# A change to a kernel

A Trainium2 kernel in Tile for eight cores. Each change is traced through the code before it is run; then its result is given, and at the end why.

## The inputs

From the reference program:

~~~python
kernel_name = 'mk_adj_preln_d1_adj_r2_a94aad'
_drawn_inputs = setup_float32
def setup_float32(seed: int=0):
    np.random.seed(seed)
    _w = jnp.asarray
    def _rec_inputs():
        import jax
        import jax.numpy as jnp
        _gk = jax.random.key(0)
        x = 7.22e-05 + 1 * jax.random.normal(jax.random.fold_in(_gk, 1), (8, 1024, 512), jnp.float32)
        _a = jax.random.bernoulli(jax.random.fold_in(_gk, 2), 0.015625, (8, 1024, 1024))
        _a = jnp.logical_or(_a, jnp.swapaxes(_a, -1, -2))
        _a = jnp.logical_or(_a, jnp.eye(1024, dtype=bool))
        _af = _a.astype(jnp.float32)
        _af = _af * jax.random.uniform(jax.random.fold_in(_gk, 3), (8, 1024, 1024), jnp.float32, 0.05, 4.42607)
        adj = _af
        return (x, adj)
    x, adj = _rec_inputs()
    def _L0_gnn_setup():
        import jax, jax.numpy as jnp
        import numpy as np
        NUM_HEADS = 16
        key = jax.random.key(0)
        ks = jax.random.split(key, 7)
        B, N, D = (16, 256, 512)
        return {'x': jax.random.normal(ks[0], (B, N, D), dtype=jnp.float32), 'spatial_encoding': jax.random.normal(ks[1], (B, N, N), dtype=jnp.float32), 'edge_encoding': jax.random.normal(ks[2], (B, N, N), dtype=jnp.float32), 'Wq': jax.random.normal(ks[3], (D, D), dtype=jnp.float32) * D ** (-0.5), 'Wk': jax.random.normal(ks[4], (D, D), dtype=jnp.float32) * D ** (-0.5), 'Wv': jax.random.normal(ks[5], (D, D), dtype=jnp.float32) * D ** (-0.5), 'Wo': jax.random.normal(ks[6], (D, D), dtype=jnp.float32) * D ** (-0.5)}
    _L0_gnn_all = _L0_gnn_setup()
    _L0_gnn_in = {k: v for k, v in _L0_gnn_all.items() if k in ('Wq', 'Wk', 'Wv', 'Wo')}
    del _L0_gnn_all
    return {'x': x, 'adj': adj, 'L0_gnn_Wq': _L0_gnn_in['Wq'], 'L0_gnn_Wk': _L0_gnn_in['Wk'], 'L0_gnn_Wv': _L0_gnn_in['Wv'], 'L0_gnn_Wo': _L0_gnn_in['Wo']}
def setup_float32(seed=0):
    import zlib
    import numpy as np
    out = dict(_drawn_inputs(seed))
    spreads = {}
    factors = {'L0_gnn_Wq': 3.331, 'L0_gnn_Wk': 3.282}
    for name, (base, spread) in spreads.items():
        noise = np.random.default_rng([zlib.crc32(name.encode()), seed]).standard_normal(out[name].shape)
        drawn = base * np.exp(spread * noise) if base else spread * noise
        out[name] = jnp.asarray(drawn.astype(out[name].dtype))
    for name, factor in factors.items():
        out[name] = (out[name] * factor).astype(out[name].dtype)
    return out
def setup_inputs():
    return {k: jnp.asarray(v).astype(jnp.bfloat16) for k, v in setup_float32(0).items()}
~~~

## The kernel

This version passes the check below.

~~~python
from concourse import mybir
import concourse.bass as bass
import concourse.masks as masks
BF = mybir.dt.bfloat16
F32 = mybir.dt.float32
ACTF = mybir.ActivationFunctionType
ALU = mybir.AluOpType
AX = mybir.AxisListType
N, D, H, HD = 1024, 512, 16, 32
NT = N // 128
KT = D // 128
HG = 4
NC2 = 512
SCALE = D ** -0.5
EPS = 1e-5
def input_shard_spec():
    ax = ("core_a", "core_b", "hbm")
    return {"x": (ax, None, None), "adj": (ax, None, None)}
def kernel(tc, ins, outs):
    nc = tc.nc
    x, adj = ins["x"], ins["adj"]
    out = outs[0]
    with (
        tc.sbuf_pool(name="const", bufs=1) as cp,
        tc.sbuf_pool(name="work", bufs=2) as wp,
        tc.sbuf_pool(name="pp", bufs=10) as pp,
        tc.psum_pool(name="ps_s", bufs=2) as ps_s,
        tc.psum_pool(name="ps_a", bufs=1) as ps_a,
        tc.psum_pool(name="ps_m", bufs=2) as ps_m,
    ):
        setup = tc.sbuf_pool(name="setup", bufs=1)
        sp = setup.__enter__()
        ident = cp.tile([128, 128], BF, name="ident")
        masks.make_identity(nc, ident[:])
        ones = cp.tile([128, 32], BF, name="ones")
        nc.vector.memset(ones[:], 1.0)
        xs = cp.tile([128, NT, D], BF, name="xs")
        xr = x[0].rearrange("(t p) d -> p t d", p=128)
        for i in range(4):
            nc.sync.dma_start(out=xs[:, 2 * i:2 * i + 2, :], in_=xr[:, 2 * i:2 * i + 2, :])
        wraw = {}
        for nm in ("Wq", "Wk", "Wv", "Wo"):
            w = sp.tile([128, KT, D], BF, name="raw" + nm)
            wr = ins["L0_gnn_" + nm][:, :].rearrange("(t p) d -> p t d", p=128)
            nc.scalar.dma_start(out=w[:], in_=wr)
            wraw[nm] = w
        adjs = sp.tile([128, NT, N], BF, name="adjs")
        ar = adj[0].rearrange("(t p) m -> p t m", p=128)
        for i in range(4):
            nc.sync.dma_start(out=adjs[:, 2 * i:2 * i + 2, :], in_=ar[:, 2 * i:2 * i + 2, :])
        st = cp.tile([128, NT, 6], F32, name="st")
        mv = cp.tile([128, NT, 2], F32, name="mv")
        for t in range(NT):
            nc.vector.bn_stats(st[:, t, :], xs[:, t, :])
            nc.vector.bn_aggr(mv[:, t, :], st[:, t, :])
        ve = cp.tile([128, NT], F32, name="ve")
        nc.vector.tensor_scalar(ve[:], mv[:, :, 1], EPS, None, op0=ALU.add)
        sd = cp.tile([128, NT], F32, name="sd")
        nc.scalar.activation(sd[:], ve[:], ACTF.Sqrt)
        rs = cp.tile([128, NT], F32, name="rs")
        nc.vector.reciprocal(rs[:], sd[:])
        hT = cp.tile([128, KT, N], BF, name="hT")
        hn = sp.tile([128, NT, D], BF, name="hn")
        for t in range(NT):
            nc.vector.tensor_scalar(hn[:, t, :], xs[:, t, :], mv[:, t, 0:1], rs[:, t:t + 1],
                                    op0=ALU.subtract, op1=ALU.mult)
        wT = {}
        def trans_w(nm):
            wt = cp.tile([128, KT, D], BF, name="T" + nm)
            for kt in range(KT):
                p = ps_m.tile([128, 512], BF, name="misc")
                for ot in range(KT):
                    nc.tensor.transpose(p[:, ot * 128:(ot + 1) * 128],
                                        wraw[nm][:, ot, kt * 128:(kt + 1) * 128], ident[:])
                nc.scalar.copy(wt[:, kt, :], p[:])
            wT[nm] = wt
        trans_w("Wq")
        trans_w("Wk")
        for kt in range(KT):
            for hf in range(2):
                p = ps_m.tile([128, 512], BF, name="misc")
                for j in range(4):
                    t = hf * 4 + j
                    nc.tensor.transpose(p[:, j * 128:(j + 1) * 128],
                                        hn[:, t, kt * 128:(kt + 1) * 128], ident[:])
                nc.vector.tensor_scalar(hT[:, kt, hf * 512:(hf + 1) * 512], p[:], 0.0, None, op0=ALU.max)
        qT = [cp.tile([128, N], BF, name=f"qT{g}") for g in range(HG)]
        kT = [cp.tile([128, N], BF, name=f"kT{g}") for g in range(HG)]
        V = [cp.tile([128, D], BF, name=f"V{t}") for t in range(NT)]
        def proj_qk(dst, nm, g, hf):
            p = ps_m.tile([128, 512], F32, name="misc")
            for kt in range(KT):
                nc.tensor.matmul(p[:], wT[nm][:, kt, g * 128:(g + 1) * 128],
                                 hT[:, kt, hf * 512:(hf + 1) * 512], start=kt == 0, stop=kt == KT - 1)
            nc.vector.tensor_copy(dst[g][:, hf * 512:(hf + 1) * 512], p[:])
        def proj_v(t):
            p = ps_m.tile([128, 512], F32, name="misc")
            for kt in range(KT):
                nc.tensor.matmul(p[:], hT[:, kt, t * 128:(t + 1) * 128], wT["Wv"][:, kt, :],
                                 start=kt == 0, stop=kt == KT - 1)
            nc.vector.tensor_copy(V[t][:], p[:])
        ET = [cp.tile([128, N], BF, name=f"ET{t}") for t in range(NT)]
        def make_E(mt):
            p = ps_m.tile([128, N], BF, name="misc")
            for t in range(NT):
                nc.tensor.transpose(p[:, t * 128:(t + 1) * 128], adjs[:, t, mt * 128:(mt + 1) * 128], ident[:])
            nc.scalar.activation(ET[mt][:], p[:], ACTF.Exp, scale=2.0)
        for hf in range(2):
            proj_qk(kT, "Wk", 0, hf)
            proj_qk(qT, "Wq", 0, hf)
        trans_w("Wv")
        for t in range(NT):
            make_E(t)
            proj_v(t)
        y = cp.tile([128, NT, D], BF, name="y")
        for c in range(N // NC2):
            oT = []
            for g in range(HG):
                if c == 0 and g + 1 < HG:
                    for hf in range(2):
                        proj_qk(kT, "Wk", g + 1, hf)
                        proj_qk(qT, "Wq", g + 1, hf)
                if c == 0 and g == 0:
                    trans_w("Wo")
                po = ps_a.tile([128, NC2], F32, name="po")
                pd = ps_a.tile([128, NC2], F32, name="pd")
                for mt in range(NT):
                    for hp in range(2):
                        ps = ps_s.tile([128, 2, NC2], F32, name="s")
                        for j in range(2):
                            h = hp * 2 + j
                            nc.tensor.matmul(ps[:, j, :], kT[g][h * 32:(h + 1) * 32, mt * 128:(mt + 1) * 128],
                                             qT[g][h * 32:(h + 1) * 32, c * NC2:(c + 1) * NC2],
                                             start=True, stop=True)
                        P = pp.tile([128, 2, NC2], BF, name="P")
                        nc.scalar.activation(P[:], ps[:], ACTF.Exp, scale=SCALE)
                        eb = ET[mt][:, c * NC2:(c + 1) * NC2].unsqueeze(1).to_broadcast([128, 2, NC2])
                        P2 = P
                        eng = nc.gpsimd if (mt % 3 == 2 and hp == 1) else nc.vector
                        eng.tensor_tensor(P2[:], P[:], eb, op=ALU.mult)
                        for j in range(2):
                            h = hp * 2 + j
                            nc.tensor.matmul(po[h * 32:(h + 1) * 32, :],
                                             V[mt][:, (g * 4 + h) * 32:(g * 4 + h + 1) * 32],
                                             P2[:, j, :], start=mt == 0, stop=mt == NT - 1)
                        for j in range(2):
                            h = hp * 2 + j
                            nc.tensor.matmul(pd[h * 32:(h + 1) * 32, :], ones[:], P2[:, j, :],
                                             start=mt == 0, stop=mt == NT - 1)
                rec = wp.tile([128, NC2], F32, name="rec")
                nc.vector.reciprocal(rec[:], pd[:])
                o = wp.tile([128, NC2], BF, name=f"o{g}")
                nc.vector.tensor_tensor(o[:], po[:], rec[:], op=ALU.mult)
                oT.append(o)
            for s in range(NC2 // 128):
                t = c * (NC2 // 128) + s
                p = ps_m.tile([128, 512], F32, name="misc")
                for g in range(HG):
                    nc.tensor.matmul(p[:], oT[g][:, s * 128:(s + 1) * 128], wT["Wo"][:, g, :],
                                     start=g == 0, stop=g == HG - 1)
                nc.vector.tensor_tensor(y[:, t, :], p[:], xs[:, t, :], op=ALU.add)
        setup.__exit__(None, None, None)
        gat = tc.sbuf_pool(name="gat", bufs=1, reuse_waits="tile")
        gp = gat.__enter__()
        every = gp.tile([128, 8, NT, D], BF, name="every")
        with tc.collective(replica_groups=[list(range(8))], shared_outs=[every[:]], sems=1) as cc:
            (recv,) = cc.sems
            inc = cc.remote_dma_broadcast_einops(every[:], y[:], remote_sem=recv, repeat="R p t d -> S p R t d")
            cc.wait_inc(recv, inc, acquire=[every[:]])
        for r in range(8):
            nc.sync.dma_start(out=out[r].rearrange("(t p) d -> p t d", p=128), in_=every[:, r])
        gat.__exit__(None, None, None)
~~~

## The check

Each version is built for the chip and then run in the instruction-level simulator with its race detector on. The run must end, and the outputs must be finite and agree with the reference within bounds. A version can fail by a data race, a semaphore race, a deadlock, NaN or inf, wrong values, a read of memory that it has not written, or a refusal by the build. The simulator fills memory that was never written with NaN and refuses most reads of bytes that still belong to an earlier tile. Tile gives a tile its slot at its first write; tiles of one tag take their slots in the order in which the code first writes them, while other ready work may be reordered; a deadlock over slots is found when the kernel is built. The race detector takes semaphore waits and drains, with what follows from them, as order. Queue order serves between TensorE's matmuls and transposes, except in the row-tile case below; on another engine it does not order a compute instruction's write after an earlier compute instruction's read, whatever the distance. It also counts as data races, when nothing orders them, two engines on one PSUM bank and 32-partition quadrant, reads included; two matmuls from different row tiles of one tiling mode into one bank and quadrant; and two Pool instructions in which different Q7 cores both read or both write the same 16 partitions, the cores being counted from each operand's start partition. A wait on an engine's compute instruction covers its earlier compute instructions. Most reads of SBUF or PSUM bytes last written under another tensor's name are refused, padding included.

## Change 1, to the kernel above

~~~diff
--- before.py
+++ after.py
@@ -5,14 +5,16 @@
 F32 = mybir.dt.float32
 ACTF = mybir.ActivationFunctionType
 ALU = mybir.AluOpType
-AX = mybir.AxisListType
+ET_ = mybir.EngineType
 N, D, H, HD = 1024, 512, 16, 32
 NT = N // 128
 KT = D // 128
 HG = 4
-NC2 = 512
+CH = 256
+NCH = N // CH
 SCALE = D ** -0.5
 EPS = 1e-5
+LAG = 4
 def input_shard_spec():
     ax = ("core_a", "core_b", "hbm")
     return {"x": (ax, None, None), "adj": (ax, None, None)}
@@ -23,142 +25,227 @@
     with (
         tc.sbuf_pool(name="const", bufs=1) as cp,
         tc.sbuf_pool(name="work", bufs=2) as wp,
-        tc.sbuf_pool(name="pp", bufs=10) as pp,
+        tc.sbuf_pool(name="pp", bufs=7) as pp,
         tc.psum_pool(name="ps_s", bufs=2) as ps_s,
         tc.psum_pool(name="ps_a", bufs=1) as ps_a,
-        tc.psum_pool(name="ps_m", bufs=2) as ps_m,
+        tc.psum_pool(name="ps_m", bufs=1) as ps_m,
     ):
         setup = tc.sbuf_pool(name="setup", bufs=1)
         sp = setup.__enter__()
-        ident = cp.tile([128, 128], BF, name="ident")
-        masks.make_identity(nc, ident[:])
-        ones = cp.tile([128, 32], BF, name="ones")
-        nc.vector.memset(ones[:], 1.0)
         xs = cp.tile([128, NT, D], BF, name="xs")
         xr = x[0].rearrange("(t p) d -> p t d", p=128)
         for i in range(4):
             nc.sync.dma_start(out=xs[:, 2 * i:2 * i + 2, :], in_=xr[:, 2 * i:2 * i + 2, :])
         wraw = {}
-        for nm in ("Wq", "Wk", "Wv", "Wo"):
-            w = sp.tile([128, KT, D], BF, name="raw" + nm)
-            wr = ins["L0_gnn_" + nm][:, :].rearrange("(t p) d -> p t d", p=128)
-            nc.scalar.dma_start(out=w[:], in_=wr)
-            wraw[nm] = w
+        for nm in ("Wk", "Wq", "Wv", "Wo"):
+            wraw[nm] = sp.tile([128, KT, D], BF, name="raw" + nm)
+        def load_w(nm, eng):
+            eng.dma_start(out=wraw[nm][:], in_=ins["L0_gnn_" + nm][:, :].rearrange("(t p) d -> p t d", p=128))
+        load_w("Wk", nc.sync)
+        load_w("Wq", nc.sync)
         adjs = sp.tile([128, NT, N], BF, name="adjs")
         ar = adj[0].rearrange("(t p) m -> p t m", p=128)
         for i in range(4):
             nc.sync.dma_start(out=adjs[:, 2 * i:2 * i + 2, :], in_=ar[:, 2 * i:2 * i + 2, :])
-        st = cp.tile([128, NT, 6], F32, name="st")
-        mv = cp.tile([128, NT, 2], F32, name="mv")
+        load_w("Wv", nc.sync)
+        load_w("Wo", nc.sync)
+        ident = cp.tile([128, 128], BF, name="ident")
+        masks.make_identity(nc, ident[:])
+        Vx = [cp.tile([128, H, HD + 1], BF, name=f"V{t}") for t in range(NT)]
         for t in range(NT):
-            nc.vector.bn_stats(st[:, t, :], xs[:, t, :])
-            nc.vector.bn_aggr(mv[:, t, :], st[:, t, :])
-        ve = cp.tile([128, NT], F32, name="ve")
-        nc.vector.tensor_scalar(ve[:], mv[:, :, 1], EPS, None, op0=ALU.add)
-        sd = cp.tile([128, NT], F32, name="sd")
-        nc.scalar.activation(sd[:], ve[:], ACTF.Sqrt)
-        rs = cp.tile([128, NT], F32, name="rs")
-        nc.vector.reciprocal(rs[:], sd[:])
+            nc.gpsimd.memset(Vx[t][:, :, HD:HD + 1], 1.0)
         hT = cp.tile([128, KT, N], BF, name="hT")
         hn = sp.tile([128, NT, D], BF, name="hn")
-        for t in range(NT):
-            nc.vector.tensor_scalar(hn[:, t, :], xs[:, t, :], mv[:, t, 0:1], rs[:, t:t + 1],
-                                    op0=ALU.subtract, op1=ALU.mult)
-        wT = {}
-        def trans_w(nm):
-            wt = cp.tile([128, KT, D], BF, name="T" + nm)
-            for kt in range(KT):
-                p = ps_m.tile([128, 512], BF, name="misc")
-                for ot in range(KT):
-                    nc.tensor.transpose(p[:, ot * 128:(ot + 1) * 128],
-                                        wraw[nm][:, ot, kt * 128:(kt + 1) * 128], ident[:])
-                nc.scalar.copy(wt[:, kt, :], p[:])
-            wT[nm] = wt
-        trans_w("Wq")
-        trans_w("Wk")
-        for kt in range(KT):
-            for hf in range(2):
-                p = ps_m.tile([128, 512], BF, name="misc")
-                for j in range(4):
-                    t = hf * 4 + j
-                    nc.tensor.transpose(p[:, j * 128:(j + 1) * 128],
-                                        hn[:, t, kt * 128:(kt + 1) * 128], ident[:])
-                nc.vector.tensor_scalar(hT[:, kt, hf * 512:(hf + 1) * 512], p[:], 0.0, None, op0=ALU.max)
+        wT = {nm: cp.tile([128, KT, D], BF, name="T" + nm) for nm in ("Wk", "Wq", "Wv", "Wo")}
         qT = [cp.tile([128, N], BF, name=f"qT{g}") for g in range(HG)]
         kT = [cp.tile([128, N], BF, name=f"kT{g}") for g in range(HG)]
-        V = [cp.tile([128, D], BF, name=f"V{t}") for t in range(NT)]
-        def proj_qk(dst, nm, g, hf):
-            p = ps_m.tile([128, 512], F32, name="misc")
-            for kt in range(KT):
-                nc.tensor.matmul(p[:], wT[nm][:, kt, g * 128:(g + 1) * 128],
-                                 hT[:, kt, hf * 512:(hf + 1) * 512], start=kt == 0, stop=kt == KT - 1)
-            nc.vector.tensor_copy(dst[g][:, hf * 512:(hf + 1) * 512], p[:])
-        def proj_v(t):
-            p = ps_m.tile([128, 512], F32, name="misc")
-            for kt in range(KT):
-                nc.tensor.matmul(p[:], hT[:, kt, t * 128:(t + 1) * 128], wT["Wv"][:, kt, :],
-                                 start=kt == 0, stop=kt == KT - 1)
-            nc.vector.tensor_copy(V[t][:], p[:])
-        ET = [cp.tile([128, N], BF, name=f"ET{t}") for t in range(NT)]
-        def make_E(mt):
-            p = ps_m.tile([128, N], BF, name="misc")
+        ET = [cp.tile([128, 2, N], BF, name=f"ET{t}") for t in range(NT // 2)]
+        y = cp.tile([128, NT, D], BF, name="y")
+        with tc.manual_schedule(engines={ET_.PE, ET_.Activation, ET_.DVE}):
+            def ln_half(hf):
+                ts = range(hf * 4, hf * 4 + 4)
+                st = wp.tile([128, 4, 6], F32, name="st")
+                mv = wp.tile([128, 4, 2], F32, name="mv")
+                for j, t in enumerate(ts):
+                    nc.vector.bn_stats(st[:, j, :], xs[:, t, :])
+                for j, t in enumerate(ts):
+                    nc.vector.bn_aggr(mv[:, j, :], st[:, j, :])
+                ve = wp.tile([128, 4], F32, name="ve")
+                nc.vector.tensor_scalar(ve[:], mv[:, :, 1], EPS, None, op0=ALU.add)
+                sd = wp.tile([128, 4], F32, name="sd")
+                nc.scalar.activation(sd[:], ve[:], ACTF.Sqrt)
+                rs = wp.tile([128, 4], F32, name="rs")
+                nc.vector.reciprocal(rs[:], sd[:])
+                for j, t in enumerate(ts):
+                    nc.vector.tensor_scalar(hn[:, t, :], xs[:, t, :], mv[:, j, 0:1], rs[:, j:j + 1],
+                                            op0=ALU.subtract, op1=ALU.mult)
+            def trans_h(hf):
+                p = ps_s.tile([128, KT, 512], BF, name="s")
+                for j in range(4):
+                    for kt in range(KT):
+                        t = hf * 4 + j
+                        nc.tensor.transpose(p[:, kt, j * 128:(j + 1) * 128],
+                                            hn[:, t, kt * 128:(kt + 1) * 128], ident[:])
+                nc.vector.tensor_scalar(hT[:, :, hf * 512:(hf + 1) * 512], p[:], 0.0, None, op0=ALU.max)
+            def trans_w(nm, pool, name, copy):
+                p = pool.tile([128, KT, 512], BF, name=name)
+                for kt in range(KT):
+                    for ot in range(KT):
+                        nc.tensor.transpose(p[:, kt, ot * 128:(ot + 1) * 128],
+                                            wraw[nm][:, ot, kt * 128:(kt + 1) * 128], ident[:])
+                copy(wT[nm][:], p[:])
+            def trans_w_part(nm, kh):
+                p = ps_m.tile([128, 2, 512], BF, name="misc")
+                for k2 in range(2):
+                    for ot in range(KT):
+                        kt = kh * 2 + k2
+                        nc.tensor.transpose(p[:, k2, ot * 128:(ot + 1) * 128],
+                                            wraw[nm][:, ot, kt * 128:(kt + 1) * 128], ident[:])
+                nc.vector.tensor_copy(wT[nm][:, kh * 2:kh * 2 + 2, :], p[:])
+            def proj_qk(dst, nm, g, hf):
+                p = ps_m.tile([128, 512], F32, name="misc")
+                for kt in range(KT):
+                    nc.tensor.matmul(p[:], wT[nm][:, kt, g * 128:(g + 1) * 128],
+                                     hT[:, kt, hf * 512:(hf + 1) * 512], start=kt == 0, stop=kt == KT - 1)
+                nc.vector.tensor_copy(dst[g][:, hf * 512:(hf + 1) * 512], p[:])
+            def proj_v(t):
+                p = ps_m.tile([128, H, HD], F32, name="misc")
+                for kt in range(KT):
+                    nc.tensor.matmul(p[:], hT[:, kt, t * 128:(t + 1) * 128], wT["Wv"][:, kt, :],
+                                     start=kt == 0, stop=kt == KT - 1)
+                nc.vector.tensor_copy(Vx[t][:, :, 0:HD], p[:])
+            def make_E(tp):
+                p = ps_s.tile([128, 2, N], BF, name="s")
+                for j in range(2):
+                    mt = tp * 2 + j
+                    for t in range(NT):
+                        nc.tensor.transpose(p[:, j, t * 128:(t + 1) * 128],
+                                            adjs[:, t, mt * 128:(mt + 1) * 128], ident[:])
+                nc.scalar.activation(ET[tp][:], p[:], ACTF.Exp, scale=2.0)
+            ln_half(0)
+            ln_half(1)
+            trans_w("Wk", ps_s, "s", nc.scalar.copy)
+            trans_w("Wq", ps_s, "s", nc.scalar.copy)
+            trans_h(0)
+            trans_h(1)
+            proj_qk(kT, "Wk", 0, 0)
+            proj_qk(qT, "Wq", 0, 0)
+            proj_qk(kT, "Wk", 0, 1)
+            for tp in range(NT // 2):
+                make_E(tp)
+            trans_w("Wv", ps_s, "s", nc.scalar.copy)
+            tiles = [(c, g, tp, h) for c in range(NCH) for g in range(HG) for tp in range(NT // 2) for h in range(4)]
+            units = [tiles[i:i + 3] for i in range(0, len(tiles), 3)]
+            NU = len(units)
+            upos = {t: i // 3 for i, t in enumerate(tiles)}
+            fill = []
             for t in range(NT):
-                nc.tensor.transpose(p[:, t * 128:(t + 1) * 128], adjs[:, t, mt * 128:(mt + 1) * 128], ident[:])
-            nc.scalar.activation(ET[mt][:], p[:], ACTF.Exp, scale=2.0)
-        for hf in range(2):
-            proj_qk(kT, "Wk", 0, hf)
-            proj_qk(qT, "Wq", 0, hf)
-        trans_w("Wv")
-        for t in range(NT):
-            make_E(t)
-            proj_v(t)
-        y = cp.tile([128, NT, D], BF, name="y")
-        for c in range(N // NC2):
-            oT = []
+                fill.append(lambda t=t: proj_v(t))
+            fill.append(lambda: proj_qk(kT, "Wk", 1, 0))
+            fill.append(lambda: proj_qk(qT, "Wq", 1, 0))
+            fill.append(lambda: proj_qk(kT, "Wk", 1, 1))
+            for g in range(2, HG):
+                fill.append(lambda g=g: proj_qk(kT, "Wk", g, 0))
+                fill.append(lambda g=g: proj_qk(qT, "Wq", g, 0))
+                fill.append(lambda g=g: proj_qk(kT, "Wk", g, 1))
+            fill.append(lambda: trans_w_part("Wo", 0))
+            fill.append(lambda: trans_w_part("Wo", 1))
             for g in range(HG):
-                if c == 0 and g + 1 < HG:
-                    for hf in range(2):
-                        proj_qk(kT, "Wk", g + 1, hf)
-                        proj_qk(qT, "Wq", g + 1, hf)
-                if c == 0 and g == 0:
-                    trans_w("Wo")
-                po = ps_a.tile([128, NC2], F32, name="po")
-                pd = ps_a.tile([128, NC2], F32, name="pd")
-                for mt in range(NT):
-                    for hp in range(2):
-                        ps = ps_s.tile([128, 2, NC2], F32, name="s")
-                        for j in range(2):
-                            h = hp * 2 + j
-                            nc.tensor.matmul(ps[:, j, :], kT[g][h * 32:(h + 1) * 32, mt * 128:(mt + 1) * 128],
-                                             qT[g][h * 32:(h + 1) * 32, c * NC2:(c + 1) * NC2],
-                                             start=True, stop=True)
-                        P = pp.tile([128, 2, NC2], BF, name="P")
-                        nc.scalar.activation(P[:], ps[:], ACTF.Exp, scale=SCALE)
-                        eb = ET[mt][:, c * NC2:(c + 1) * NC2].unsqueeze(1).to_broadcast([128, 2, NC2])
-                        P2 = P
-                        eng = nc.gpsimd if (mt % 3 == 2 and hp == 1) else nc.vector
-                        eng.tensor_tensor(P2[:], P[:], eb, op=ALU.mult)
-                        for j in range(2):
-                            h = hp * 2 + j
-                            nc.tensor.matmul(po[h * 32:(h + 1) * 32, :],
-                                             V[mt][:, (g * 4 + h) * 32:(g * 4 + h + 1) * 32],
-                                             P2[:, j, :], start=mt == 0, stop=mt == NT - 1)
-                        for j in range(2):
-                            h = hp * 2 + j
-                            nc.tensor.matmul(pd[h * 32:(h + 1) * 32, :], ones[:], P2[:, j, :],
-                                             start=mt == 0, stop=mt == NT - 1)
-                rec = wp.tile([128, NC2], F32, name="rec")
-                nc.vector.reciprocal(rec[:], pd[:])
-                o = wp.tile([128, NC2], BF, name=f"o{g}")
-                nc.vector.tensor_tensor(o[:], po[:], rec[:], op=ALU.mult)
-                oT.append(o)
-            for s in range(NC2 // 128):
-                t = c * (NC2 // 128) + s
+                fill.append(lambda g=g: proj_qk(qT, "Wq", g, 1))
+            state = {"P": {}, "po": None, "on": None, "oT": {}}
+            def do_S(u):
+                ps = ps_s.tile([128, 3, 2, CH], F32, name="s")
+                n = len(units[u])
+                for k in range(2):
+                    for j, (c, g, tp, h) in enumerate(units[u]):
+                        mt = tp * 2 + k
+                        nc.tensor.matmul(ps[:, j, k, :], kT[g][h * 32:(h + 1) * 32, mt * 128:(mt + 1) * 128],
+                                         qT[g][h * 32:(h + 1) * 32, c * CH:(c + 1) * CH],
+                                         start=k == 0, stop=k == 1, skip_group_check=True)
+                P = pp.tile([128, 3, 2, CH], BF, name="P")
+                nc.scalar.activation(P[:, 0:n], ps[:, 0:n], ACTF.Exp, scale=SCALE)
+                state["P"][u] = P
+            def do_mult(u):
+                P = state["P"][u]
+                eng = nc.gpsimd if (u % 4 == 3) else nc.vector
+                j = 0
+                while j < len(units[u]):
+                    c, g, tp, h = units[u][j]
+                    e = j
+                    while e < len(units[u]) and units[u][e][:3] == (c, g, tp):
+                        e += 1
+                    eb = ET[tp][:, :, c * CH:(c + 1) * CH]
+                    if e - j > 1:
+                        eb = eb.unsqueeze(1).to_broadcast([128, e - j, 2, CH])
+                        eng.tensor_tensor(P[:, j:e], P[:, j:e], eb, op=ALU.mult)
+                    else:
+                        eng.tensor_tensor(P[:, j], P[:, j], eb, op=ALU.mult)
+                    j = e
+            def do_AV(u):
+                P = state["P"].pop(u)
+                for j, (c, g, tp, h) in enumerate(units[u]):
+                    if tp == 0 and h == 0:
+                        state["po"] = ps_a.tile([128, 2, 4, HD + 1], F32, name="po")
+                    po = state["po"]
+                    for k in range(2):
+                        mt = tp * 2 + k
+                        for nt in range(2):
+                            nc.tensor.matmul(po[:, nt, h, :], P[:, j, k, nt * 128:(nt + 1) * 128],
+                                             Vx[mt][:, g * 4 + h, :],
+                                             start=(mt == 0 and h == 0 and nt == 0),
+                                             stop=(mt == NT - 1 and h == 3 and nt == 1),
+                                             skip_group_check=True)
+                    if tp == NT // 2 - 1 and h == 3:
+                        end_phase(c, g)
+            def end_phase(c, g):
+                po = state["po"]
+                rec = wp.tile([128, 2, 4], F32, name="rec")
+                nc.vector.reciprocal(rec[:], po[:, :, :, HD])
+                on = wp.tile([128, 2, 4, HD], BF, name="on")
+                nc.vector.tensor_tensor(on[:], po[:, :, :, 0:HD],
+                                        rec[:].unsqueeze(3).to_broadcast([128, 2, 4, HD]), op=ALU.mult)
+                pend.append((1, lambda: phase_T(c, g, on)))
+            def phase_T(c, g, on):
+                p = ps_m.tile([128, 2, 128], BF, name="misc")
+                for nt in range(2):
+                    nc.tensor.transpose(p[:, nt, :], on[:, nt].rearrange("p h d -> p (h d)"), ident[:])
+                oT = wp.tile([128, 2, 128], BF, name=f"oT{g}")
+                nc.vector.tensor_copy(oT[:], p[:])
+                state["oT"][g] = oT
+                if g == HG - 1:
+                    oTs = dict(state["oT"])
+                    for nt in range(2):
+                        pend.append((1 + nt, lambda nt=nt: out_proj(c, nt, oTs)))
+            def out_proj(c, nt, oTs):
+                t = c * 2 + nt
                 p = ps_m.tile([128, 512], F32, name="misc")
                 for g in range(HG):
-                    nc.tensor.matmul(p[:], oT[g][:, s * 128:(s + 1) * 128], wT["Wo"][:, g, :],
+                    nc.tensor.matmul(p[:], oTs[g][:, nt, :], wT["Wo"][:, g, :],
                                      start=g == 0, stop=g == HG - 1)
                 nc.vector.tensor_tensor(y[:, t, :], p[:], xs[:, t, :], op=ALU.add)
+            pend = []
+            def run_pend(force=False):
+                global_list = pend[:]
+                pend.clear()
+                for d, job in global_list:
+                    if d <= 0 or force:
+                        job()
+                    else:
+                        pend.append((d - 1, job))
+            for u in range(NU + LAG):
+                if u < NU:
+                    do_S(u)
+                if u >= LAG:
+                    do_AV(u - LAG)
+                run_pend()
+                if u < NU:
+                    do_mult(u)
+                    if fill:
+                        fill.pop(0)()
+                        if u < 3 and fill:
+                            fill.pop(0)()
+            while pend:
+                run_pend(True)
         setup.__exit__(None, None, None)
         gat = tc.sbuf_pool(name="gat", bufs=1, reuse_waits="tile")
         gp = gat.__enter__()
~~~

### Trace

1. Hunks in order.
 - Constants: `NC2` 512 becomes `CH = 256`, `NCH = 4`; `LAG = 4` is new.
 - Pools: `pp` 10 to 7 buffers, `ps_m` 2 to 1.
 - Loads: all weights move to the sync queue; `ones` goes, and `Vx` tiles [128,16,33] get a column of ones from Pool memsets.
 - LayerNorm, transposes, projections and E become functions inside `tc.manual_schedule` for PE, Activation and DVE. `ET` becomes 4 tiles of [128,2,1024].
 - The main loop becomes units of three (c,g,tp,h) tiles, with `do_S`, `do_AV` lagging by 4, `run_pend`, `do_mult`, and a `fill` list holding the remaining projections.
 - Tags: `s` [128,3,2,256] F32, `po` [128,2,4,33] F32, `misc`, `P`, `rec`, `on`, `oT{g}`.

2. PSUM space. `s` is 3·2·256·4 = 6144 bytes, three banks, times 2 = 6. The bf16 uses of `s` are 4096 bytes and fit. `po` is 264·4 = 1056 bytes, one bank. `misc` is at most 2048 bytes, one bank. The sum is 8 of 8 banks, which fits.

3. SBUF, roughly: const about 81 KiB, setup 16+16+8 = 40, `pp` 7·3 = 21, `work` a few. That is under 160 of about 208 KiB. After `setup.__exit__` the 64 KiB of `every` replaces setup's 40. No tight total arises.

4. Does `start=k == 0` in `do_S` spoil a neighbour's bank? `ps[:, j]` spans 2·256·4 = 2048 bytes, so each j owns a bank. k=0 clears that bank's bits and writes columns 0..255; k=1 finds clear bits in columns 256..511 and overwrites, as the Trainium skill's PSUM page states for a matmul without `first_mm`. Within a bank j is fixed, hence h and the row tile are fixed. Different row tiles go to different banks. A reused slot is separated by the Activation read. This is in order.

5. Does the single start on `po` serve eight column groups? It fires at mt=0, h=0, nt=0, the first matmul of the tile. The group (h=0, nt=1) then meets clear bits, and (h=1, mt=0) likewise; mt=1 adds. All outputs cover 128 partitions with disjoint columns. The sums, with column 32 as denominator, come out right.

6. Do slots cycle? P(u) is written in iteration u and last read by `do_AV` in iteration u+4, so five are live against 7. `po`: tile 15 closes group 0 inside unit 5, and `end_phase` emits both DVE reads before tile 16 writes the next `po`. `on`: queued with delay 1, it is transposed one iteration later, while phases are at least 5 iterations apart. `oT{g}` is used at latest a few iterations after g=3, with two slots. `misc` is written and evacuated within each function. No cycle appears.

7. Multiplication shapes: for unit 5, tile 15 is (0,0,3,3) and tiles 16, 17 are (0,1,0,0) and (0,1,0,1). The inner loop takes j=0 alone as [128,2,256], then j=1..2 as [128,2,2,256] against the broadcast ET[0]. Shapes match. The last unit holds 256 − 85·3 = 1 tile, and the activation reads only `ps[:, 0:n]`, with n=1. Pool touches SBUF only, with start partition 0 on all operands.

8. Who writes what the loop reads, and when? Before the loop, `proj_qk(kT, "Wk", 0, 0)`, `proj_qk(qT, "Wq", 0, 0)` and `proj_qk(kT, "Wk", 0, 1)` fill group 0. Everything else comes from `fill`. Its indices: 0..7 `proj_v`, 8 kT[1] half 0, 9 qT[1] half 0, 10 kT[1] half 1, 11..13 group 2, 14..16 group 3, 17..18 Wo, 19..22 qT half 1.
 The pops happen at the end of an iteration: `fill.pop(0)()`, and one more for `u < 3`. Completed counts after u=0,1,2,3,4,5,6 are 2,4,6,7,8,9,10.

9. V first: `do_AV(0)` runs in iteration 4 with 7 items done, so Vx[0..6] are written; unit 0 needs Vx[0] and Vx[1]. Unit 4 needs Vx[6], Vx[7] in iteration 8, with all eight done. Closed by the counts.

10. Group 1: is kT[1] written by its first read? Unit 5 contains tiles 16 and 17, both g=1. `do_S(5)` is the first call of iteration 5, when 8 items are done: exactly the eight `proj_v`. Its matmul reads `kT[g][h * 32:(h + 1) * 32, mt * 128:(mt + 1) * 128]` = kT[1][0:32, 0:128] and qT[1][0:32, 0:256]. Item 8, which writes kT[1] half 0, is popped only at the end of iteration 5. Item 9, qT[1] half 0, comes at the end of iteration 6, so unit 6 too reads qT[1] unwritten. No other line writes either tile: `proj_qk` with g=1 appears only in `fill`. `upos`, which could have tied fills to their readers, is computed and never used.

11. Could scheduling rescue it? The reading matmul is traced before the writing copy, so the dependency drawn is at most write-after-read. PE and DVE are also held in manual order. The later `tensor_copy` cannot come ahead of it. What is read is a tile with no write yet.

12. Remaining groups: group 2 starts at tile 32, unit 10, with 13 items done, covering items 11 and 12. Group 3 starts at tile 48, unit 16, with 19 done. c=2 starts at tile 128, unit 42, long after the list empties. kT[1] half 1 is needed at tile 24, unit 8, with 11 done. Only units 5 and 6 are short.

13. Weighing: the unwritten kT[1]/qT[1] read in unit 5 is certain on every schedule, and no other fault was found. The printed lines do not show whether the builder itself objects to reading a tile without a slot, or the simulator reads NaN-filled bytes. The forecast is failure as a read of never-written memory, first at `do_S(5)`.

Verdict before the run: it reads memory that it has not written, or goes out of bounds (chance of passing: 3 in 100).

### Result

The version read memory that it had not written, or went out of bounds.

~~~text
concourse.bass_interp.WorkerFailure: Worker process crashed during simulation: 1 (exit code 1), 2 (exit code 1), 3 (exit code 1), 4 (exit code 1), 5 (exit code 1), 6 (exit code 1), 7 (exit code 1), 8 (exit code 1)
Worker 1 raised RuntimeError: Attempt to read data for sbuf tensor kT1_165 (id: 32) accessed memory that's uninitialized
(The other workers' errors are in this exception's `raised`, and on stderr.)
~~~

## Trying a fix

Step 10 found this fault. The message's `kT1_165` is `kT[1]`, which `do_S(5)` reads after eight fills, all `proj_v`. Both half-0 projections of group 1 must run by iteration 4, without delaying any `Vx` or `kT[1]` half 1 past its reader.

~~~diff
--- before.py
+++ after.py
@@ -140,8 +140,10 @@
             upos = {t: i // 3 for i, t in enumerate(tiles)}
             fill = []
-            for t in range(NT):
+            for t in range(NT - 2):
                 fill.append(lambda t=t: proj_v(t))
             fill.append(lambda: proj_qk(kT, "Wk", 1, 0))
             fill.append(lambda: proj_qk(qT, "Wq", 1, 0))
+            for t in range(NT - 2, NT):
+                fill.append(lambda t=t: proj_v(t))
             fill.append(lambda: proj_qk(kT, "Wk", 1, 1))
             for g in range(2, HG):
~~~

Eight fills precede iteration 5: `Vx[0]` to `Vx[5]`, then `kT[1]` and `qT[1]` half 0. `Vx[6]` and `Vx[7]` follow in iterations 5 and 6, before `do_AV(4)` in iteration 8; `kT[1]` half 1 comes in iteration 7, before `do_S(8)`. Later fills keep their places and no space total changes. What remains is a fault beyond unit 5 that the early stop hid; none shows in the code. Chance of passing: 88 in 100.

The patched version passed the check.

The run confirms that the order of the fills was the fault and that it hid no second one in the simulator; the patched version was not run on a chip. The patch cures the fault and gives up nothing of the change: the same fills run, with the last two `proj_v` placed after the half-0 projections of group 1. "must run by iteration 4" is too narrow: a fill at the start of iteration 5, before `do_S(5)`, also serves. Another place to mend is the popping rule `if u < 3 and fill`.

## Why change 1 failed

The deciding rule comes from the code and the message: a copy traced after its reader gives that reader no data. The original kernel issued `proj_qk` for `g + 1` at the start of group g, before its readers.

A chip would be harmed too (not run): the code makes the matmul use whatever bytes lie there.

The trace in hindsight. Step 10 decided it with the counts of step 8, and both hold. The counts recomputed agree with the trace, 13 before unit 10, 19 before unit 16 and 11 before unit 8 included; the patched version keeps these counts and changes only the order of the items within the first ten. One sentence of step 8 is too wide: not everything else comes from `fill`, since `make_E` writes `ET` and Pool memsets write the ones column of `Vx` before the loop; the counts do not depend on it. The doubt left in step 13, builder or simulator, is settled: the build went through and the simulator refused the read. The trace named no second fault, and the passing run showed none.

To carry over. When producers are moved into a list popped a few per iteration, count the entries completed before each consumer's first unit, including units that straddle two groups, and compare with the producer's index.
